# Channel-mix matmul taken directly from the fp32 operands for every tile, with the high/low split pipeline, its buffers and semaphores removed and the Pool loop and warm-up table rewritten

A Trainium2 kernel in raw Bass, reviewed for correctness before it was run.

## The reference

~~~python
import numpy as np
import jax
import jax.numpy as jnp
def _softmax(x, axis=-1):
    return jax.nn.softmax(x, axis=axis)
def _gelu(x):
    return jax.nn.gelu(x, approximate=True)
def _silu(x):
    return jax.nn.silu(x)
def _sigmoid(x):
    return jax.nn.sigmoid(x)
def _layernorm(x, axis=-1, eps=1e-05):
    m = jnp.mean(x, axis=axis, keepdims=True)
    v = jnp.var(x, axis=axis, keepdims=True)
    return (x - m) / jnp.sqrt(v + eps)
def _scatter_add(tgt, idx, src, axis=0):
    return tgt.at[idx].add(src)
def _segment_sum(src, seg, n):
    return jax.ops.segment_sum(src, seg, n)
kernel_name = 'mk_adaln_ffn_d1_seqx_r8_947eaa'
def setup_inputs(seed: int=0):
    np.random.seed(seed)
    _w = jnp.asarray
    def _rec_inputs():
        import jax
        import jax.numpy as jnp
        _rk = jax.random.key(seed)
        x = -0.000125 + 0.9999 * jax.random.normal(jax.random.fold_in(_rk, 1), (128, 32, 512), jnp.float32)
        _lenS = 32 - jax.random.randint(jax.random.fold_in(_rk, 7), (128,), 0, max(1, 32 // 4) + 1, jnp.int32)
        _lenS2 = 32 - jax.random.randint(jax.random.fold_in(_rk, 8), (128,), 0, max(1, 32 // 4) + 1, jnp.int32)
        cond_128 = 0.0061147 + 1.02565 * jax.random.normal(jax.random.fold_in(_rk, 11), (128, 128), jnp.float32)
        return (x, cond_128)
    x, cond_128 = _rec_inputs()
    def _L0_cond_setup():
        import jax, jax.numpy as jnp
        import numpy as np
        K = 8
        T = 1.0
        D_EMBD = 128
        IN_C = 32
        OUT_C = 32
        BS = 32
        H = 512
        HID = 128
        key = jax.random.key(seed)
        ks = jax.random.split(key, 10)
        s = lambda fan_in: 1.0 / np.sqrt(fan_in)
        return {'x': jax.random.normal(ks[0], (BS, IN_C, H), dtype=jnp.float32), 'embedding': jax.random.normal(ks[1], (BS, D_EMBD), dtype=jnp.float32), 'W0': jax.random.normal(ks[2], (D_EMBD, HID), dtype=jnp.float32) * s(D_EMBD), 'b0': jnp.zeros((HID,), dtype=jnp.float32), 'W1': jax.random.normal(ks[3], (HID, HID), dtype=jnp.float32) * s(HID), 'b1': jnp.zeros((HID,), dtype=jnp.float32), 'W2': jax.random.normal(ks[4], (HID, K), dtype=jnp.float32) * s(HID), 'b2': jnp.zeros((K,), dtype=jnp.float32), 'weight': jax.random.normal(ks[5], (K, OUT_C, IN_C, 1), dtype=jnp.float32) * s(IN_C), 'bias_k': jax.random.normal(ks[6], (K, OUT_C), dtype=jnp.float32) * 0.1}
    _L0_cond_all = _L0_cond_setup()
    _L0_cond_in = {k: v for k, v in _L0_cond_all.items() if k in ('W0', 'b0', 'W1', 'b1', 'W2', 'b2', 'weight', 'bias_k')}
    del _L0_cond_all
    def _L0_ffn_setup():
        import jax, jax.numpy as jnp
        import numpy as np
        B, S, D, O, R, E = (4, 256, 512, 512, 16, 8)
        SCALING = 32.0 / 16.0
        key = jax.random.key(seed)
        ks = jax.random.split(key, 7)
        x = jax.random.normal(ks[0], (B, S, D), dtype=jnp.float32)
        W_base = jax.random.normal(ks[1], (O, D), dtype=jnp.float32) * 0.02
        b_base = jnp.zeros((O,), dtype=jnp.float32)
        A_w = jax.random.normal(ks[2], (R, D), dtype=jnp.float32) * 0.02
        B_w = jax.random.normal(ks[3], (O, R), dtype=jnp.float32) * 0.02
        router_w = jax.random.normal(ks[4], (E, D), dtype=jnp.float32) * 0.02
        cores = jax.random.normal(ks[5], (E, R, R), dtype=jnp.float32)
        return {'x': x, 'W_base': W_base, 'b_base': b_base, 'A_w': A_w, 'B_w': B_w, 'router_w': router_w, 'cores': cores}
    _L0_ffn_all = _L0_ffn_setup()
    _L0_ffn_in = {k: v for k, v in _L0_ffn_all.items() if k in ('W_base', 'b_base', 'A_w', 'B_w', 'router_w', 'cores')}
    del _L0_ffn_all
    return {'x': x, 'cond_128': cond_128, 'L0_cond_W0': _L0_cond_in['W0'], 'L0_cond_b0': _L0_cond_in['b0'], 'L0_cond_W1': _L0_cond_in['W1'], 'L0_cond_b1': _L0_cond_in['b1'], 'L0_cond_W2': _L0_cond_in['W2'], 'L0_cond_b2': _L0_cond_in['b2'], 'L0_cond_weight': _L0_cond_in['weight'], 'L0_cond_bias_k': _L0_cond_in['bias_k'], 'L0_ffn_W_base': _L0_ffn_in['W_base'], 'L0_ffn_b_base': _L0_ffn_in['b_base'], 'L0_ffn_A_w': _L0_ffn_in['A_w'], 'L0_ffn_B_w': _L0_ffn_in['B_w'], 'L0_ffn_router_w': _L0_ffn_in['router_w'], 'L0_ffn_cores': _L0_ffn_in['cores']}
def reference(x, cond_128, L0_cond_W0, L0_cond_b0, L0_cond_W1, L0_cond_b1, L0_cond_W2, L0_cond_b2, L0_cond_weight, L0_cond_bias_k, L0_ffn_W_base, L0_ffn_b_base, L0_ffn_A_w, L0_ffn_B_w, L0_ffn_router_w, L0_ffn_cores):
    import jax
    import jax.numpy as jnp
    def _L0_cond_ref(x, embedding, W0, b0, W1, b1, W2, b2, weight, bias_k):
        import jax, jax.numpy as jnp
        import numpy as np
        K = 8
        T = 1.0
        D_EMBD = 128
        IN_C = 32
        OUT_C = 32
        BS = 32
        H = 512
        HID = 128
        h = jax.nn.gelu(embedding @ W0 + b0, approximate=False)
        h = jax.nn.gelu(h @ W1 + b1, approximate=False)
        att = jax.nn.softmax((h @ W2 + b2) / T, axis=-1)
        agg_w = jnp.einsum('bk,koi->boi', att, weight[..., 0])
        agg_b = att @ bias_k
        out = jnp.einsum('boi,bih->boh', agg_w, x) + agg_b[:, :, None]
        return out
    def _L0_ffn_ref(x, W_base, b_base, A_w, B_w, router_w, cores):
        import jax, jax.numpy as jnp
        import numpy as np
        B, S, D, O, R, E = (4, 256, 512, 512, 16, 8)
        SCALING = 32.0 / 16.0
        result = jnp.einsum('bsd,od->bso', x, W_base) + b_base
        ax = jnp.einsum('bsd,rd->bsr', x, A_w)
        probs = jax.nn.softmax(jnp.einsum('bsd,ed->bse', x, router_w), axis=-1)
        per_expert = jnp.einsum('bsr,erq->bseq', ax, cores)
        mixed = jnp.einsum('bseq,bse->bsq', per_expert, probs)
        result = result + jnp.einsum('bsr,or->bso', mixed, B_w) * SCALING
        return result
    x = x + _L0_ffn_ref(_L0_cond_ref(x, cond_128, L0_cond_W0, L0_cond_b0, L0_cond_W1, L0_cond_b1, L0_cond_W2, L0_cond_b2, L0_cond_weight, L0_cond_bias_k), L0_ffn_W_base, L0_ffn_b_base, L0_ffn_A_w, L0_ffn_B_w, L0_ffn_router_w, L0_ffn_cores)
    return x
_drawn_inputs = setup_inputs
def setup_inputs(seed=0):
    import zlib
    import numpy as np
    out = dict(_drawn_inputs(seed))
    spreads = {'L0_cond_b0': (0.0, 0.8),
     'L0_cond_b1': (0.0, 0.683),
     'L0_cond_b2': (0.0, 0.648),
     'L0_ffn_b_base': (0.0, 0.1)}
    factors = {'L0_cond_bias_k': 3.347, 'L0_ffn_router_w': 8.0}
    for name, (base, spread) in spreads.items():
        noise = np.random.default_rng([zlib.crc32(name.encode()), seed]).standard_normal(out[name].shape)
        drawn = base * np.exp(spread * noise) if base else spread * noise
        out[name] = jnp.asarray(drawn.astype(out[name].dtype))
    for name, factor in factors.items():
        out[name] = (out[name] * factor).astype(out[name].dtype)
    return out
~~~

## The kernel before

This version passed the check below.

~~~python
from contextlib import ExitStack
import concourse.bass as bass
from concourse import mybir
F32 = mybir.dt.float32
F32R = mybir.dt.float32r
ALU = mybir.AluOpType
ACT = mybir.ActivationFunctionType
AX_X = mybir.AxisListType.X
P = 128
GROUP = 8
WARM = (9, 3, 2, 9, 4, 4, 0, 4)
def adaln_ffn(nc, x, cond, W0, b0, W1, b1, W2, b2, weight, bias_k, W_base, b_base, A_w, B_w,
              router_w, cores, out):
    BATCH, CH, D = x.shape
    KC = W2.shape[1]
    O = W_base.shape[0]
    E, R, _ = cores.shape
    SPT = P // CH
    TILES = BATCH * CH // P
    GROUPS = TILES // GROUP
    DC = D // P
    OH = O // 2
    SM = R + E
    COLS = (OH + SM, OH)
    SCALING = 2.0
    KW, KB = KC * CH * CH // P, KC * CH // P
    AC = 8
    STACK = 3 * KC
    assert E * R == P and O % 2 == 0 and D % P == 0 and TILES % GROUP == 0 and BATCH == P
    HIGH, MIDDLE, LOW, BIAS = 0, 32, 64, 96
    UNSPLIT = 4
    YBUFS = 4
    NBIAS = 5
    x_t = x.rearrange("(g j s) c d -> g j (s c) d", j=GROUP, s=SPT)
    out_t = out.rearrange("(g j s) c d -> g j (s c) d", j=GROUP, s=SPT)
    with ExitStack() as ctx:
        def sb(name, shape, dt=F32):
            return ctx.enter_context(nc.sbuf_tensor(name, shape, dt))
        def ps(name, shape):
            return ctx.enter_context(nc.psum_tensor(name, shape, F32))
        def sem(name):
            return ctx.enter_context(nc.semaphore(name))
        ident = sb("ident", [P, P])
        ones_r = sb("ones_r", [P, P], F32R)
        gelu_one = sb("gelu_one", [P, 1])
        cond_sb = sb("cond_sb", [P, P])
        condT = sb("condT", [P, P])
        W0_sb = sb("W0_sb", [P, P])
        W1_sb = sb("W1_sb", [P, P])
        W2_sb = sb("W2_sb", [P, KC])
        b0_col = sb("b0_col", [P, 1])
        b1_col = sb("b1_col", [P, 1])
        b2_bc = sb("b2_bc", [P, KC])
        h1T = sb("h1T", [P, P])
        h2T = sb("h2T", [P, P])
        clog = sb("clog", [P, KC])
        cnmax = sb("cnmax", [P, 1])
        cexp = sb("cexp", [P, KC])
        csum = sb("csum", [P, 1])
        crinv = sb("crinv", [P, 1])
        att = sb("att", [P, KC])
        att_h = sb("att_h", [P, KC], F32R)
        att3 = sb("att3", [P, 3, KC])
        attS = sb("attS", [STACK, P], F32R)
        kw = sb("kw", [P, KW])
        kw_h = sb("kw_h", [P, KW], F32R)
        kw_l = sb("kw_l", [P, KW], F32R)
        kb = sb("kb", [P, KB])
        kb_h = sb("kb_h", [P, KB], F32R)
        kb_l = sb("kb_l", [P, KB], F32R)
        kwS = sb("kwS", [STACK, CH + 1, CH], F32R)
        ablk = sb("ablk", [P, TILES, SPT, CH])
        aggb_hl = sb("aggb_hl", [P, 2, CH], F32R)
        aggb_col = sb("aggb_col", [P, TILES])
        bias_rows = sb("bias_rows", [P, TILES * P])
        Wb_sb = sb("Wb_sb", [P, O // P, D])
        ar_sb = sb("ar_sb", [SM, D])
        Bw_sb = sb("Bw_sb", [P, O // P, R])
        bb_row = sb("bb_row", [1, O])
        cores_sb = sb("cores_sb", [P, R])
        WT_h = sb("WT_h", [P, DC, 2, COLS[0]], F32R)
        WT_l = sb("WT_l", [P, DC, 2, COLS[0]], F32R)
        wsum_s = sb("wsum_s", [P, SM])
        wsum_parts = sb("wsum_parts", [P, O // P, DC])
        scrap = sb("scrap", [P, O // P, P])
        scrap_ar = sb("scrap_ar", [SM, D])
        wsum_col = sb("wsum_col", [P, O // P])
        wsum_a = sb("wsum_a", [SM, 1])
        wsum_hl = sb("wsum_hl", [O // P, 2, P], F32R)
        bb_hl = sb("bb_hl", [1, 2, O], F32R)
        core_h = sb("core_h", [P, BIAS], F32R)
        core_l = sb("core_l", [P, BIAS], F32R)
        tail_w = sb("tail_w", [P, O], F32R)
        x_sb = sb("x_sb", [P, GROUP, D])
        x_h = sb("x_h", [P, 2, D], F32R)
        x_l = sb("x_l", [P, 2, D], F32R)
        ablk_h = sb("ablk_h", [P, 2, P], F32R)
        ablk_l = sb("ablk_l", [P, 2, P], F32R)
        yT_h = sb("yT_h", [P, YBUFS, DC, P], F32R)
        yT_l = sb("yT_l", [P, YBUFS, DC, P], F32R)
        small = sb("small", [P, SM])
        nmax = sb("nmax", [P, 1])
        eprob = sb("eprob", [P, E])
        esum = sb("esum", [P, 1])
        rinv = sb("rinv", [P, 1])
        z = sb("z", [P, E, R])
        zT_h = sb("zT_h", [P, P], F32R)
        zT_l = sb("zT_l", [P, P], F32R)
        tail_s = sb("tail_s", [P, 2, P], F32R)
        out_sb = sb("out_sb", [P, GROUP, O])
        pm = [ps("pm0", [P, 2, 512]), ps("pm1", [P, 2, 512])]
        pq = ps("pq", [P, 2, 512])
        px = ps("px", [P, 512])
        pz = ps("pz", [P, 512])
        agg_banks = [pq[:], pm[1][:], pm[0][:], pq[:]]
        w_banks = [pm[0][:, 0], pm[0][:, 1], pm[1][:, 0], pm[1][:, 1]]
        arT = pz[:, P:P + DC * SM]
        bwT = pm[1][0:R, 1]
        wsumT = pm[1][0:O // P, 0, 0:P]
        wsum_bc = pz[:, 0:SM]
        def pm_of(g, j):
            return pq if last_tile(g, j) else pm[j % 2]
        def pzT(g, j):
            return (px if last_tile(g, j) else pz)[:, 0:P]
        def pmT(g, j):
            return (px if last_tile(g, j) else pz)[0:BIAS, P:2 * P]
        def yT_bank(g, j):
            return pq[:, 1] if is_tile(g, j, 1) else px[:]
        ld_cond, ld_w0, ld_w1, ld_w2 = sem("ld_cond"), sem("ld_w0"), sem("ld_w1"), sem("ld_w2")
        ld_b0, ld_b1, ld_b2, ld_kw, ld_kb = sem("ld_b0"), sem("ld_b1"), sem("ld_b2"), sem("ld_kw"), sem("ld_kb")
        ld_ar, ld_bw, ld_bb = sem("ld_ar"), sem("ld_bw"), sem("ld_bb")
        ld_wb = [sem(f"ld_wb{k}") for k in range(DC)]
        ld_cores = sem("ld_cores")
        ld_x = [sem(f"ld_x{j}") for j in range(GROUP)]
        stored = [sem(f"stored{j}") for j in range(GROUP)]
        rows_back = sem("rows_back")
        tail_rows = sem("tail_rows")
        ones_set, zeros_set, ablk_zero_d, ablk_zero_p = (
            sem("ones_set"), sem("zeros_set"), sem("ablk_zero_d"), sem("ablk_zero_p"))
        ident_ok, tail_s_set = sem("ident_ok"), sem("tail_s_set")
        condT_ps, condT_ok = sem("condT_ps"), sem("condT_ok")
        h1_ps, h1_ok, h2_ps, h2_ok = sem("h1_ps"), sem("h1_ok"), sem("h2_ps"), sem("h2_ok")
        clog_ps, clog_ok, cnmax_ok, cexp_ok = sem("clog_ps"), sem("clog_ok"), sem("cnmax_ok"), sem("cexp_ok")
        crinv_ok, att_ok, att3_ok, attT_ps, attS_ok = (
            sem("crinv_ok"), sem("att_ok"), sem("att3_ok"), sem("attT_ps"), sem("attS_ok"))
        kw_h_ok, kw_l_ok, kwS_back = sem("kw_h_ok"), sem("kw_l_ok"), sem("kwS_back")
        kb_h_ok, kb_l_ok, kbS_back = sem("kb_h_ok"), sem("kb_l_ok"), sem("kbS_back")
        aggw_ps, ablk_a, ablk_d = sem("aggw_ps"), sem("ablk_a"), sem("ablk_d")
        aggb_ps, aggb_hl_ok, aggb_col_ok = sem("aggb_ps"), sem("aggb_hl_ok"), sem("aggb_col_ok")
        arT_ps, arT_h_ok, arT_l_ok = sem("arT_ps"), sem("arT_h_ok"), sem("arT_l_ok")
        wT_ps, wT_h_ok, wT_l_ok = sem("wT_ps"), sem("wT_h_ok"), sem("wT_l_ok")
        wsum_parts_ok, wsum_last_ok, wsum_a_ok, wsum_col_ok, wsum_ps = (
            sem("wsum_parts_ok"), sem("wsum_last_ok"), sem("wsum_a_ok"), sem("wsum_col_ok"), sem("wsum_ps"))
        wsum_h_ok, wsum_l_ok, wsum_s_ok = sem("wsum_h_ok"), sem("wsum_l_ok"), sem("wsum_s_ok")
        bb_h_ok, bb_l_ok = sem("bb_h_ok"), sem("bb_l_ok")
        bwT_ps, bwT_h_ok, bwT_l_ok = sem("bwT_ps"), sem("bwT_h_ok"), sem("bwT_l_ok")
        core_h_ok, core_l_ok = sem("core_h_ok"), sem("core_l_ok")
        mix_h_ok, x_l_ok, mix_l_ok = sem("mix_h_ok"), sem("x_l_ok"), sem("mix_l_ok")
        yT_ps, yT_h_ok = sem("yT_ps"), sem("yT_h_ok")
        yT_l_ok, y0_l_ok = sem("yT_l_ok"), sem("y0_l_ok")
        u_ps = sem("u_ps")
        small_ok, nmax_ok, eprob_ok, rinv_ok, z_ok = (
            sem("small_ok"), sem("nmax_ok"), sem("eprob_ok"), sem("rinv_ok"), sem("z_ok"))
        zT_ps, zT_h_ok, zT_l_ok = sem("zT_ps"), sem("zT_h_ok"), sem("zT_l_ok")
        mT_ps, mT_h_ok, mT_l_ok = sem("mT_ps"), sem("mT_h_ok"), sem("mT_l_ok")
        brow_ok = sem("brow_ok")
        tail_ps = [sem("tail_ps0"), sem("tail_ps1")]
        final_ok = [sem("final_ok0"), sem("final_ok1")]
        block = ctx.enter_context(nc.Block())
        def tile_of(g, j):
            return g * GROUP + j
        def nth_of_parity(g, j):
            return g * (GROUP // 2) + j // 2
        def wait_past(eng, semaphore, n):
            if not (isinstance(n, int) and n <= 0):
                eng.wait_ge(semaphore, n)
        def back(g, j, n):
            return (g, j - n) if j >= n else (g - 1, j - n + GROUP)
        def ahead(g, j, n):
            return (g, j + n) if j + n < GROUP else (g + 1, j + n - GROUP)
        def real(g, j):
            return not isinstance(g, int) or 0 <= tile_of(g, j) < TILES
        def is_tile(g, j, t):
            return isinstance(g, int) and tile_of(g, j) == t
        def is_split(g, j):
            return not isinstance(g, int) or UNSPLIT <= tile_of(g, j) < TILES
        def ablk_of(g, j):
            return ablk[:, bass.ds(tile_of(g, j), 1), :, :].rearrange("p t s o -> p (t s o)")
        def first(g, j):
            return is_tile(g, j, 0)
        def last_tile(g, j):
            return is_tile(g, j, TILES - 1)
        def run(eng, step, closing=None):
            for j in range(GROUP):
                step(0, j)
            with eng.Fori(1, GROUPS - 1) as g:
                for j in range(GROUP):
                    step(g, j)
            for j in range(GROUP - 2 if closing else GROUP):
                step(GROUPS - 1, j)
            if closing:
                closing(*((GROUPS - 1, GROUP - n) for n in (3, 2, 1)))
        @block.sync
        def _(sp):
            def load_wb(k):
                sp.dma_start(Wb_sb[:, :, k * P:(k + 1) * P],
                             W_base[:, k * P:(k + 1) * P].rearrange("(c p) d -> p c d", p=P)).then_inc(ld_wb[k], 16)
            def stack_kw(n, part):
                sp.dma_start(kwS[n * KC:(n + 1) * KC, 0:CH, :].bitcast(F32), part[:].bitcast(F32)).then_inc(kwS_back, 16)
            def stack_kb(n, part):
                sp.dma_start(kwS[n * KC:(n + 1) * KC, CH, :].bitcast(F32), part[:].bitcast(F32)).then_inc(kbS_back, 16)
            def load_x(g, j):
                sp.dma_start(x_sb[:, j, :], x_t[g, j]).then_inc(ld_x[j], 16)
            sp.dma_start(cond_sb[:], cond).then_inc(ld_cond, 16)
            sp.dma_start(W0_sb[:], W0).then_inc(ld_w0, 16)
            sp.dma_start(kw[:], weight.rearrange("k (h o) i one -> (k h) (o i one)", h=P // KC)).then_inc(ld_kw, 16)
            sp.dma_start(W1_sb[:], W1).then_inc(ld_w1, 16)
            load_wb(0)
            sp.wait_ge(kw_h_ok, 1)
            stack_kw(0, kw_h)
            stack_kw(1, kw_h)
            sp.wait_ge(kw_l_ok, 1)
            stack_kw(2, kw_l)
            load_wb(1)
            load_wb(2)
            load_wb(3)
            load_x(0, 0)
            load_x(0, 1)
            sp.wait_ge(kb_h_ok, 1)
            stack_kb(0, kb_h)
            stack_kb(1, kb_h)
            sp.wait_ge(kb_l_ok, 1)
            stack_kb(2, kb_l)
            load_x(0, 2)
            load_x(0, 3)
            sp.wait_ge(aggb_hl_ok, 2)
            for r, part in enumerate((0, 1, 0)):
                sp.dma_start(bias_rows[BIAS + r:BIAS + r + 1, :],
                             aggb_hl[:, part, :].bitcast(F32)).then_inc(rows_back, 16)
            sp.wait_ge(zeros_set, 1)
            sp.wait_ge(bb_l_ok, 1)
            sp.dma_start(tail_w[BIAS + 3:BIAS + NBIAS, :].bitcast(F32),
                         bb_hl[:].rearrange("p r o -> p (r o)").bitcast(F32)).then_inc(tail_rows, 16)
            load_x(0, 4)
            sp.wait_ge(wsum_h_ok, 1)
            sp.wait_ge(wsum_l_ok, 1)
            for r, part in enumerate((0, 0, 1)):
                sp.dma_start(tail_w[BIAS + r:BIAS + r + 1, :].bitcast(F32),
                             wsum_hl[:, part, :].bitcast(F32)).then_inc(tail_rows, 16)
            for j in range(5, GROUP):
                load_x(0, j)
            def store(g, j):
                n = nth_of_parity(g, j)
                if last_tile(g, j):
                    for h in range(2):
                        cols = slice(h * OH, (h + 1) * OH)
                        sp.wait_ge(final_ok[j % 2], n + h + 1)
                        sp.dma_start(out_t[g, j][:, cols], out_sb[:, j, cols]).then_inc(stored[j], 16)
                else:
                    sp.wait_ge(final_ok[j % 2], n + 1)
                    sp.dma_start(out_t[g, j], out_sb[:, j, :]).then_inc(stored[j], 16)
            def step(g, j):
                if real(g, j):
                    store(g, j)
                    if real(g + 1, j):
                        sp.wait_ge(yT_ps, tile_of(g, j) + 1)
                        load_x(g + 1, j)
            run(sp, step)
            for j in range(GROUP):
                sp.wait_ge(stored[j], 16 * (GROUPS + (1 if j == GROUP - 1 else 0)))
        @block.gpsimd
        def _(pool):
            pool.memset(ident[:], 0.0).then_inc(ident_ok, 1)
            pool.wait_ge(ident_ok, 1)
            pool.affine_select(out=ident[:], in_=ident[:], compare_op=ALU.not_equal, fill=1.0, base=0,
                               pattern=[[-1, P]], channel_multiplier=1).then_inc(ident_ok, 1)
            pool.dma_start(b0_col[:], b0.unsqueeze(1)).then_inc(ld_b0, 16)
            pool.dma_start(b1_col[:], b1.unsqueeze(1)).then_inc(ld_b1, 16)
            pool.dma_start(W2_sb[:], W2).then_inc(ld_w2, 16)
            pool.dma_start(b2_bc[:], b2.unsqueeze(0).to_broadcast([P, KC])).then_inc(ld_b2, 16)
            pool.dma_start(kb[:], bias_k.rearrange("k (h o) -> (k h) o", h=P // KC)).then_inc(ld_kb, 16)
            pool.wait_ge(ident_ok, 2)
            pool.memset(ablk[:, TILES // 2:TILES], 0.0).then_inc(ablk_zero_p, 1)
            pool.dma_start(ar_sb[0:R, :], A_w).then_inc(ld_ar, 16)
            pool.dma_start(ar_sb[R:SM, :], router_w).then_inc(ld_ar, 16)
            pool.dma_start(Bw_sb[:], B_w.rearrange("(c p) r -> p c r", p=P)).then_inc(ld_bw, 16)
            pool.dma_start(bb_row[:], b_base.unsqueeze(0)).then_inc(ld_bb, 16)
            pool.dma_start(cores_sb[:], cores.rearrange("e r q -> (e r) q")).then_inc(ld_cores, 16)
            pool.wait_ge(ablk_zero_p, 1)
            pool.memset(core_h[:].bitcast(F32), 0.0)
            pool.memset(core_l[:].bitcast(F32), 0.0)
            pool.memset(tail_w[:].bitcast(F32), 0.0).then_inc(zeros_set, 1)
            pool.wait_ge(zeros_set, 1)
            pool.memset(tail_s[BIAS:P].bitcast(F32), 1.0).then_inc(tail_s_set, 1)
            pool.wait_ge(tail_s_set, 1)
            pool.wait_ge(ld_bb, 16)
            pool.tensor_copy(bb_hl[0:1, 0, :], bb_row[:]).then_inc(bb_h_ok, 1)
            pool.wait_ge(bb_h_ok, 1)
            pool.tensor_tensor(bb_hl[0:1, 1, :], bb_row[:], bb_hl[0:1, 0, :].bitcast(F32),
                               ALU.subtract).then_inc(bb_l_ok, 1)
            pool.wait_ge(bb_l_ok, 1)
            pool.wait_ge(rows_back, 16 * 3)
            def bias_rows_of(g, j):
                m = tile_of(g, j)
                par = j % 2
                if is_split(*ahead(g, j, 2)):
                    pool.wait_ge(mix_l_ok, m + 3 - UNSPLIT)
                else:
                    wait_past(pool, brow_ok, m)
                wait_past(pool, tail_ps[par], 2 * nth_of_parity(g, j))
                pool.tensor_copy(tail_s[BIAS:BIAS + 3, par, :],
                                 bias_rows[BIAS:BIAS + 3, bass.ds(m * P, P)]).then_inc(brow_ok, 1)
            def low_mix(g, j):
                par = j % 2
                n = tile_of(g, j) + 1 - UNSPLIT
                pool.wait_ge(mix_h_ok, n)
                pool.tensor_tensor(x_l[:, par, :], x_sb[:, j, :], x_h[:, par, :].bitcast(F32),
                                   ALU.subtract).then_inc(x_l_ok, 1)
                pool.wait_ge(x_l_ok, n)
                pool.tensor_tensor(ablk_l[:, par, :], ablk_of(g, j), ablk_h[:, par, :].bitcast(F32),
                                   ALU.subtract).then_inc(mix_l_ok, 1)
            def step(g, j):
                bias_rows_of(g, j)
                if is_split(*ahead(g, j, 3)):
                    pool.wait_ge(brow_ok, tile_of(g, j) + 1)
                    low_mix(*ahead(g, j, 3))
            run(pool, step)
        @block.tensor
        def _(pe):
            def mix(g, j):
                t = tile_of(g, j)
                if is_split(g, j):
                    pe.wait_ge(mix_l_ok, t + 1 - UNSPLIT)
                else:
                    pe.wait_ge(ld_x[j], 16 * (g + 1))
                if not is_tile(g, j, 1):
                    wait_past(pe, yT_l_ok, t - 1)
                par = j % 2
                if is_split(g, j):
                    terms = [(x_h[:, par], ablk_h[:, par]), (x_h[:, par], ablk_l[:, par]), (x_l[:, par], ablk_h[:, par])]
                else:
                    terms = [(x_sb[:, j], ablk_of(g, j))]
                for k in range(DC):
                    for n, (stationary, moving) in enumerate(terms):
                        last = pe.matmul(yT_bank(g, j)[:, k * P:(k + 1) * P], stationary[:, k * P:(k + 1) * P], moving,
                                         start=(n == 0), stop=(n == len(terms) - 1))
                last.then_inc(yT_ps, 1)
            def product(g, j, half, k0=0, k1=DC):
                par = j % 2
                if half == 0 and not last_tile(g, j):
                    wait_past(pe, final_ok[par], nth_of_parity(g, j))
                for k in range(k0, k1):
                    if first(g, j) and half == 0:
                        pe.wait_ge(y0_l_ok, k // (DC // 2) + 1)
                        pe.wait_ge(wT_l_ok, k + 1)
                    for n, (s, w) in enumerate(((yT_h, WT_h), (yT_h, WT_l), (yT_l, WT_h))):
                        last = pe.matmul(pm_of(g, j)[:, half, 0:COLS[half]], s[:, j % YBUFS, k, :],
                                         w[:, k, half, 0:COLS[half]],
                                         start=(k == 0 and n == 0), stop=(k == DC - 1 and n == 2))
                if half == 0:
                    last.then_inc(u_ps, 1)
            def z_transpose(g, j):
                m = tile_of(g, j)
                pe.wait_ge(z_ok, m + 1)
                pe.transpose(pzT(g, j), z[:].rearrange("p e r -> p (e r)"), ident[:]).then_inc(zT_ps, 1)
            def core_product(g, j):
                pe.wait_ge(zT_l_ok, tile_of(g, j) + 1)
                for n, (s, w) in enumerate(((core_h, zT_h), (core_h, zT_l), (core_l, zT_h))):
                    last = pe.matmul(pmT(g, j), s[:], w[:], start=(n == 0), stop=(n == 2))
                last.then_inc(mT_ps, 1)
            def tail(g, j):
                m = tile_of(g, j)
                par = j % 2
                pe.wait_ge(mT_l_ok, m + 1)
                for half in range(2):
                    pe.matmul(pm_of(g, j)[:, half, 0:OH], tail_s[:, par, :],
                              tail_w[:, half * OH:(half + 1) * OH],
                              start=False, stop=True, skip_group_check=True).then_inc(tail_ps[par], 1)
            def keep_busy(n, bank=pq[:, 0]):
                for _ in range(n):
                    pe.transpose(bank[:, 0:P], ident[:], ident[:])
            def transposes_w(k):
                pe.wait_ge(ld_wb[k], 16)
                for c in range(O // P):
                    last = pe.transpose(w_banks[k][:, c * P:(c + 1) * P],
                                        Wb_sb[:, c, k * P:(k + 1) * P], ident[:])
                last.then_inc(wT_ps, 1)
            pe.wait_ge(ident_ok, 2)
            keep_busy(WARM[0])
            pe.wait_ge(ld_cond, 16)
            pe.transpose(pz[:, 0:P], cond_sb[:], ident[:]).then_inc(condT_ps, 1)
            keep_busy(WARM[1])
            pe.wait_ge(ld_w0, 16)
            pe.wait_ge(condT_ok, 1)
            pe.matmul(pz[:, P:2 * P], W0_sb[:], condT[:], start=True, stop=True).then_inc(h1_ps, 1)
            keep_busy(WARM[2])
            pe.wait_ge(ld_w1, 16)
            pe.wait_ge(h1_ok, 1)
            pe.matmul(pz[:, 0:P], W1_sb[:], h1T[:], start=True, stop=True).then_inc(h2_ps, 1)
            keep_busy(WARM[7])
            pe.wait_ge(ld_w2, 16)
            pe.wait_ge(h2_ok, 1)
            pe.matmul(pz[:, P:P + KC], h2T[:], W2_sb[:], start=True, stop=True).then_inc(clog_ps, 1)
            transposes_w(0)
            keep_busy(WARM[3])
            pe.wait_ge(att3_ok, 2)
            pe.transpose(pz[0:STACK, 0:P], att3[:].rearrange("p n k -> p (n k)"), ident[:]).then_inc(attT_ps, 1)
            transposes_w(1)
            pe.wait_ge(kwS_back, 16 * 3)
            pe.wait_ge(attS_ok, 1)
            for n, banks in enumerate(agg_banks):
                if n == 2:
                    keep_busy(WARM[4], px)
                    pe.wait_ge(wT_l_ok, 2)
                if n == 3:
                    keep_busy(WARM[5], px)
                    pe.wait_ge(ablk_a, 1)
                for c in range(AC):
                    last = pe.matmul(banks[0:CH, c // 4, (c % 4) * P:(c % 4 + 1) * P], kwS[:, n * AC + c, :], attS[:],
                                     start=True, stop=True)
                last.then_inc(aggw_ps, 1)
            pe.wait_ge(ablk_d, 1)
            transposes_w(2)
            transposes_w(3)
            pe.wait_ge(ld_ar, 32)
            for k in range(DC):
                last = pe.transpose(arT[:, k * SM:(k + 1) * SM], ar_sb[:, k * P:(k + 1) * P], ident[0:SM, 0:SM])
            last.then_inc(arT_ps, 1)
            keep_busy(WARM[6], px)
            pe.wait_ge(ablk_a, 3)
            pe.wait_ge(ablk_d, 2)
            mix(0, 0)
            mix(0, 1)
            pe.wait_ge(arT_l_ok, 1)
            pe.wait_ge(kbS_back, 16 * 3)
            pe.matmul(pz[:, 2 * P:2 * P + CH], attS[:], kwS[:, CH, :], start=True, stop=True)
            pe.matmul(pz[0:CH, 3 * P:4 * P], kwS[:, CH, :], attS[:], start=True, stop=True)
            pe.wait_ge(wsum_a_ok, 1)
            pe.matmul(wsum_bc, wsum_a[:].to_broadcast([SM, P]), ident[0:SM, 0:SM],
                      start=True, stop=True).then_inc(aggb_ps, 1)
            def transposes_bw():
                pe.wait_ge(ld_bw, 16)
                for c in range(O // P):
                    last = pe.transpose(bwT[:, c * P:(c + 1) * P], Bw_sb[:, c, :], ident[:])
                last.then_inc(bwT_ps, 1)
            def column_sums():
                pe.wait_ge(wsum_col_ok, 1)
                pe.transpose(wsumT, wsum_col[:], ident[:]).then_inc(wsum_ps, 1)
            def step(g, j):
                r = back(g, j, 1)
                if first(*r):
                    pe.wait_ge(wsum_l_ok, 1)
                    pe.wait_ge(yT_l_ok, 1)
                product(g, j, 0)
                if first(g, j):
                    transposes_bw()
                if first(*r):
                    pe.wait_ge(core_l_ok, 1)
                if real(*r):
                    core_product(*r)
                mix(*ahead(g, j, 2))
                if first(g, j):
                    column_sums()
                if first(*r):
                    pe.wait_ge(tail_rows, 64)
                if first(*r):
                    pe.wait_ge(bwT_l_ok, 1)
                product(g, j, 1, 0, 1)
                if real(*r):
                    tail(*r)
                product(g, j, 1, 1, DC)
                if first(g, j):
                    pe.wait_ge(aggb_col_ok, SPT)
                z_transpose(g, j)
            def closing(y, a, b):
                product(*a, 0)
                core_product(*y)
                product(*b, 0)
                tail(*y)
                z_transpose(*a)
                product(*a, 1)
                core_product(*a)
                z_transpose(*b)
                product(*b, 1, 0, DC // 2)
                tail(*a)
                core_product(*b)
                product(*b, 1, DC // 2, DC)
                tail(*b)
            run(pe, step, closing)
        @block.scalar
        def _(act):
            def high_yT(g, j):
                act.wait_ge(yT_ps, tile_of(g, j) + 1)
                act.activation(yT_h[:, j % YBUFS].rearrange("p c t -> p (c t)"), yT_bank(g, j), ACT.Copy).then_inc(yT_h_ok, 1)
            def exps(g, j):
                act.wait_ge(nmax_ok, tile_of(g, j) + 1)
                act.activation(eprob[:], small[:, R:SM], ACT.Exp, bias=nmax[:, 0:1],
                               accum_out=esum[:, 0:1]).then_inc(eprob_ok, 1)
            def high_zT(g, j):
                act.wait_ge(zT_ps, tile_of(g, j) + 1)
                act.activation(zT_h[:], pzT(g, j), ACT.Copy).then_inc(zT_h_ok, 1)
            def high_mT(g, j):
                act.wait_ge(mT_ps, tile_of(g, j) + 1)
                wait_past(act, tail_ps[j % 2], 2 * nth_of_parity(g, j))
                act.activation(tail_s[0:BIAS, j % 2, :], pmT(g, j), ACT.Copy).then_inc(mT_h_ok, 1)
            def high_mix(g, j):
                act.wait_ge(ld_x[j], 16 * (g + 1))
                act.activation(x_h[:, j % 2, :], x_sb[:, j, :], ACT.Copy)
                act.activation(ablk_h[:, j % 2, :], ablk_of(g, j), ACT.Copy).then_inc(mix_h_ok, 1)
            def high_w(k):
                act.wait_ge(wT_ps, k + 1)
                act.activation(WT_h[:, k, :, 0:OH], w_banks[k].rearrange("p (h o) -> p h o", h=2),
                               ACT.Copy).then_inc(wT_h_ok, 1)
            def block_diagonal(n, b0=0, b1=2):
                act.wait_ge(aggw_ps, n + 1)
                c0, c1 = n * AC + b0 * AC // 2, n * AC + b1 * AC // 2
                from_ps = agg_banks[n][0:CH, b0:b1].rearrange("p b (c t s) -> p t (b c) s", c=AC // 2, s=SPT)
                for s in range(SPT):
                    last = act.activation(ablk[s * CH:(s + 1) * CH, :, s, c0:c1], from_ps[:, :, :, s],
                                          ACT.Copy)
                last.then_inc(ablk_a, 1)
            act.wait_ge(ones_set, 1)
            act.activation(gelu_one[:], ones_r[:, 0:1].bitcast(F32), ACT.Gelu)
            act.wait_ge(ld_b0, 16)
            act.wait_ge(h1_ps, 1)
            act.activation(h1T[:], pz[:, P:2 * P], ACT.Gelu, bias=b0_col[:, 0:1]).then_inc(h1_ok, 1)
            act.wait_ge(ld_b1, 16)
            act.wait_ge(h2_ps, 1)
            act.activation(h2T[:], pz[:, 0:P], ACT.Gelu, bias=b1_col[:, 0:1]).then_inc(h2_ok, 1)
            act.wait_ge(cnmax_ok, 1)
            act.activation(cexp[:], clog[:], ACT.Exp, bias=cnmax[:, 0:1], accum_out=csum[:, 0:1]).then_inc(cexp_ok, 1)
            high_w(0)
            act.wait_ge(attT_ps, 1)
            act.activation(attS[:], pz[0:STACK, 0:P], ACT.Copy).then_inc(attS_ok, 1)
            high_w(1)
            act.wait_ge(ablk_zero_d, 1)
            act.wait_ge(ablk_zero_p, 1)
            block_diagonal(0)
            block_diagonal(2)
            block_diagonal(3, 0, 1)
            high_w(2)
            high_w(3)
            act.wait_ge(arT_ps, 1)
            act.activation(WT_h[:, :, 0, OH:OH + SM], arT.rearrange("p (c s) -> p c s", c=DC),
                           ACT.Copy).then_inc(arT_h_ok, 1)
            act.activation(scrap_ar[:], ar_sb[:], ACT.Copy,
                           accum_out=wsum_a[:, 0:1]).then_inc(wsum_a_ok, 1)
            high_yT(0, 0)
            high_yT(0, 1)
            act.wait_ge(ld_wb[DC - 1], 16)
            for c in range(O // P):
                act.activation(scrap[:, c, :], Wb_sb[:, c, (DC - 1) * P:DC * P], ACT.Copy,
                               accum_out=wsum_parts[:, c, DC - 1:DC]).then_inc(wsum_last_ok, 1)
            def low_rank_weights():
                act.wait_ge(bwT_ps, 1)
                act.wait_ge(zeros_set, 1)
                for row in (HIGH, MIDDLE):
                    act.activation(tail_w[row:row + R, :], bwT, ACT.Copy,
                                   scale=SCALING).then_inc(bwT_h_ok, 1)
                act.wait_ge(ld_cores, 16)
                act.activation(core_h[:].rearrange("p (n c) -> p n c", n=3)[:, :, 0:R],
                               cores_sb[:].unsqueeze(1).to_broadcast([P, 3, R]), ACT.Copy).then_inc(core_h_ok, 1)
            def step(g, j):
                r = back(g, j, 1)
                if real(*r):
                    high_zT(*r)
                if is_split(*ahead(g, j, 3)):
                    high_mix(*ahead(g, j, 3))
                if real(*r):
                    high_mT(*r)
                exps(g, j)
                if first(g, j):
                    act.wait_ge(wsum_ps, 1)
                    act.activation(wsum_hl[:, 0, :], wsumT, ACT.Copy).then_inc(wsum_h_ok, 1)
                high_yT(*ahead(g, j, 2))
                if first(g, j):
                    low_rank_weights()
            def closing(y, a, b):
                high_zT(*y)
                high_mT(*y)
                exps(*a)
                high_zT(*a)
                exps(*b)
                high_mT(*a)
                high_zT(*b)
                high_mT(*b)
            run(act, step, closing)
        @block.vector
        def _(dve):
            def low(out_, whole, high):
                return dve.tensor_tensor(out_, whole, high.bitcast(F32), ALU.subtract)
            def low_yT(g, j):
                dve.wait_ge(yT_h_ok, tile_of(g, j) + 1)
                low(yT_l[:, j % YBUFS].rearrange("p c t -> p (c t)"), yT_bank(g, j),
                    yT_h[:, j % YBUFS].rearrange("p c t -> p (c t)")).then_inc(yT_l_ok, 1)
            def small_columns(g, j):
                m = tile_of(g, j)
                wait_past(dve, z_ok, m)
                dve.wait_ge(u_ps, m + 1)
                dve.scalar_tensor_tensor(out=small[:], in0=wsum_s[:], scalar=aggb_col[:, bass.ds(m, 1)],
                                         in1=pm_of(g, j)[:, 0, OH:OH + SM],
                                         op0=ALU.mult, op1=ALU.add).then_inc(small_ok, 1)
                dve.wait_ge(small_ok, m + 1)
                dve.tensor_reduce(nmax[:], small[:, R:SM], AX_X, ALU.max, negate=True).then_inc(nmax_ok, 1)
            def routed(g, j):
                m = tile_of(g, j)
                dve.wait_ge(eprob_ok, m + 1)
                dve.reciprocal(rinv[:], esum[:]).then_inc(rinv_ok, 1)
                wait_past(dve, zT_ps, m)
                dve.wait_ge(rinv_ok, m + 1)
                dve.scalar_tensor_tensor(out=z[:], in0=small[:, 0:R].unsqueeze(1).to_broadcast([P, E, R]),
                                         scalar=rinv[:, 0:1], in1=eprob[:].unsqueeze(2).to_broadcast([P, E, R]),
                                         op0=ALU.mult, op1=ALU.mult).then_inc(z_ok, 1)
            def low_zT(g, j):
                dve.wait_ge(zT_h_ok, tile_of(g, j) + 1)
                low(zT_l[:], pzT(g, j), zT_h[:]).then_inc(zT_l_ok, 1)
            def low_mT(g, j):
                dve.wait_ge(brow_ok, tile_of(g, j) + 1)
                dve.wait_ge(mT_h_ok, tile_of(g, j) + 1)
                low(tail_s[MIDDLE:MIDDLE + R, j % 2, :], pmT(g, j)[MIDDLE:MIDDLE + R, :],
                    tail_s[MIDDLE:MIDDLE + R, j % 2, :]).then_inc(mT_l_ok, 1)
            def final(g, j):
                par = j % 2
                n = nth_of_parity(g, j)
                wait_past(dve, stored[j], 16 * g)
                if last_tile(g, j):
                    for h in range(2):
                        cols = slice(h * OH, (h + 1) * OH)
                        dve.wait_ge(tail_ps[par], 2 * n + h + 1)
                        dve.tensor_tensor(out_sb[:, j, cols], pm_of(g, j)[:, h, 0:OH], x_sb[:, j, cols],
                                          ALU.add).then_inc(final_ok[par], 1)
                else:
                    dve.wait_ge(tail_ps[par], 2 * (n + 1))
                    dve.tensor_tensor(out_sb[:, j, :].rearrange("p (h o) -> p h o", h=2), pm_of(g, j)[:, :, 0:OH],
                                      x_sb[:, j, :].rearrange("p (h o) -> p h o", h=2),
                                      ALU.add).then_inc(final_ok[par], 1)
            def low_w(k):
                dve.wait_ge(wT_h_ok, k + 1)
                low(WT_l[:, k, :, 0:OH], w_banks[k].rearrange("p (h o) -> p h o", h=2),
                    WT_h[:, k, :, 0:OH]).then_inc(wT_l_ok, 1)
            def sum_w(k):
                dve.wait_ge(ld_wb[k], 16)
                dve.tensor_reduce(wsum_parts[:, :, k], Wb_sb[:, :, k * P:(k + 1) * P], AX_X,
                                  ALU.add).then_inc(wsum_parts_ok, 1)
            def block_diagonal(n, b0=0, b1=2):
                dve.wait_ge(aggw_ps, n + 1)
                c0, c1 = n * AC + b0 * AC // 2, n * AC + b1 * AC // 2
                from_ps = agg_banks[n][0:CH, b0:b1].rearrange("p b (c t s) -> p t (b c) s", c=AC // 2, s=SPT)
                for s in range(SPT):
                    last = dve.tensor_copy(ablk[s * CH:(s + 1) * CH, :, s, c0:c1], from_ps[:, :, :, s])
                last.then_inc(ablk_d, 1)
            dve.memset(ones_r[:].bitcast(F32), 1.0).then_inc(ones_set, 1)
            dve.memset(ablk[:, 0:TILES // 2], 0.0).then_inc(ablk_zero_d, 1)
            dve.wait_ge(condT_ps, 1)
            dve.tensor_copy(condT[:], pz[:, 0:P]).then_inc(condT_ok, 1)
            dve.wait_ge(ld_kw, 16)
            dve.tensor_copy(kw_h[:], kw[:]).then_inc(kw_h_ok, 1)
            dve.wait_ge(kw_h_ok, 1)
            low(kw_l[:], kw[:], kw_h[:]).then_inc(kw_l_ok, 1)
            sum_w(0)
            dve.wait_ge(ld_b2, 16)
            dve.wait_ge(clog_ps, 1)
            dve.tensor_tensor(clog[:], pz[:, P:P + KC], b2_bc[:], ALU.add).then_inc(clog_ok, 1)
            dve.wait_ge(clog_ok, 1)
            dve.tensor_reduce(cnmax[:], clog[:], AX_X, ALU.max, negate=True).then_inc(cnmax_ok, 1)
            dve.wait_ge(cexp_ok, 1)
            dve.reciprocal(crinv[:], csum[:]).then_inc(crinv_ok, 1)
            dve.wait_ge(crinv_ok, 1)
            dve.tensor_scalar(att_h[:], cexp[:], crinv[:, 0:1], None, ALU.mult).then_inc(att_ok, 1)
            dve.tensor_scalar(att[:], cexp[:], crinv[:, 0:1], None, ALU.mult).then_inc(att_ok, 1)
            dve.wait_ge(att_ok, 2)
            dve.tensor_copy(att3[:, 0::2, :], att_h[:].bitcast(F32).unsqueeze(1).to_broadcast([P, 2, KC])
                            ).then_inc(att3_ok, 1)
            low(att3[:, 1, :], att[:], att_h[:]).then_inc(att3_ok, 1)
            low_w(0)
            dve.wait_ge(ld_kb, 16)
            dve.tensor_copy(kb_h[:], kb[:]).then_inc(kb_h_ok, 1)
            dve.wait_ge(kb_h_ok, 1)
            low(kb_l[:], kb[:], kb_h[:]).then_inc(kb_l_ok, 1)
            sum_w(1)
            low_w(1)
            dve.wait_ge(ablk_zero_d, 1)
            dve.wait_ge(ablk_zero_p, 1)
            block_diagonal(1)
            sum_w(2)
            block_diagonal(3, 1, 2)
            low_w(2)
            low_w(3)
            dve.wait_ge(arT_h_ok, 1)
            low(WT_l[:, :, 0, OH:OH + SM], arT.rearrange("p (c s) -> p c s", c=DC),
                WT_h[:, :, 0, OH:OH + SM]).then_inc(arT_l_ok, 1)
            dve.wait_ge(yT_h_ok, 1)
            for c in (0, DC // 2):
                low(yT_l[:, 0, c:c + DC // 2].rearrange("p c t -> p (c t)"), px[:, c * P:(c + DC // 2) * P],
                    yT_h[:, 0, c:c + DC // 2].rearrange("p c t -> p (c t)")).then_inc(y0_l_ok, 1)
            dve.wait_ge(aggb_ps, 1)
            dve.tensor_copy(aggb_hl[:, 0, :], pz[:, 2 * P:2 * P + CH]).then_inc(aggb_hl_ok, 1)
            dve.wait_ge(aggb_hl_ok, 1)
            low(aggb_hl[:, 1, :], pz[:, 2 * P:2 * P + CH], aggb_hl[:, 0, :]).then_inc(aggb_hl_ok, 1)
            for s in range(SPT):
                dve.tensor_copy(aggb_col[s * CH:(s + 1) * CH, :],
                                pz[0:CH, 3 * P:4 * P].rearrange("p (t s) -> p s t", s=SPT)[:, s, :]
                                ).then_inc(aggb_col_ok, 1)
            dve.tensor_copy(wsum_s[:], wsum_bc).then_inc(wsum_s_ok, 1)
            low_yT(0, 1)
            dve.wait_ge(wsum_parts_ok, DC - 1)
            dve.wait_ge(wsum_last_ok, O // P)
            dve.tensor_reduce(wsum_col[:], wsum_parts[:], AX_X, ALU.add).then_inc(wsum_col_ok, 1)
            dve.wait_ge(wsum_s_ok, 1)
            dve.wait_ge(aggb_col_ok, SPT)
            def low_rank_weights():
                dve.wait_ge(bwT_h_ok, 2)
                dve.scalar_tensor_tensor(out=tail_w[LOW:LOW + R, :], in0=bwT, scalar=SCALING,
                                         in1=tail_w[HIGH:HIGH + R, :].bitcast(F32),
                                         op0=ALU.mult, op1=ALU.subtract).then_inc(bwT_l_ok, 1)
                dve.wait_ge(core_h_ok, 1)
                low(core_l[:, 0:R], cores_sb[:], core_h[:, 0:R])
                for row in (MIDDLE, LOW):
                    last = low(core_l[:, row:row + R], cores_sb[:], core_h[:, 0:R])
                last.then_inc(core_l_ok, 1)
            def step(g, j):
                r = back(g, j, 1)
                if real(*r):
                    low_zT(*r)
                small_columns(g, j)
                if real(*r):
                    low_mT(*r)
                if first(g, j):
                    dve.wait_ge(wsum_h_ok, 1)
                    low(wsum_hl[:, 1, :], wsumT, wsum_hl[:, 0, :]).then_inc(wsum_l_ok, 1)
                routed(g, j)
                if real(*r):
                    final(*r)
                low_yT(*ahead(g, j, 2))
                if first(g, j):
                    low_rank_weights()
            def closing(y, a, b):
                low_zT(*y)
                small_columns(*a)
                low_mT(*y)
                routed(*a)
                small_columns(*b)
                low_zT(*a)
                routed(*b)
                final(*y)
                low_mT(*a)
                low_zT(*b)
                final(*a)
                low_mT(*b)
                final(*b)
            run(dve, step, closing)
_INS = ['x', 'cond_128', 'L0_cond_W0', 'L0_cond_b0', 'L0_cond_W1', 'L0_cond_b1', 'L0_cond_W2', 'L0_cond_b2',
        'L0_cond_weight', 'L0_cond_bias_k', 'L0_ffn_W_base', 'L0_ffn_b_base', 'L0_ffn_A_w', 'L0_ffn_B_w',
        'L0_ffn_router_w', 'L0_ffn_cores']
def kernel(**inputs):
    import numpy as _np
    import concourse.bacc as _bacc
    from concourse import mybir as _mybir
    from concourse.bass_utils import run_bass_kernel_spmd as _run
    nc = _bacc.Bacc("TRN2", target_bir_lowering=False, num_devices=1)
    arrays, args = {}, []
    for name in _INS:
        a = _np.ascontiguousarray(inputs[name])
        arrays[f"in_{name}_dram"] = a
        args.append(nc.dram_tensor(f"in_{name}_dram", a.shape, _mybir.dt.from_np(a.dtype), kind="ExternalInput").ap())
    out = nc.dram_tensor("out_0_dram", inputs['x'].shape, _mybir.dt.float32, kind="ExternalOutput").ap()
    adaln_ffn(nc, *args, out)
    r = _run(nc, [arrays], core_ids=[0])
    return r.results[0]["out_0_dram"]
~~~

## The change

The per-sample channel mix used fp32 operands for the first four tiles. For the rest it used three float32r products, prepared by ScalarE (`high_mix`) and Pool (`low_mix`). This version multiplies `x_sb` by the resident block-diagonal `ablk` in fp32 for all 32 tiles, so the split buffers, three semaphores and two engine stages disappear. Pool is left with only the bias rows and runs them in a plain loop over groups 1 to 3. The warm-up counts become a table keyed by name with the same values.

~~~diff
--- before.py
+++ after.py
@@ -7,9 +7,9 @@
 ACT = mybir.ActivationFunctionType
 AX_X = mybir.AxisListType.X
 P = 128
 GROUP = 8
-WARM = (9, 3, 2, 9, 4, 4, 0, 4)
+WARM = {"start": 9, "condT": 3, "h1": 2, "h2": 4, "clog": 9, "agg2": 4, "agg3": 4}
 def adaln_ffn(nc, x, cond, W0, b0, W1, b1, W2, b2, weight, bias_k, W_base, b_base, A_w, B_w,
               router_w, cores, out):
     BATCH, CH, D = x.shape
     KC = W2.shape[1]
@@ -27,9 +27,8 @@
     AC = 8
     STACK = 3 * KC
     assert E * R == P and O % 2 == 0 and D % P == 0 and TILES % GROUP == 0 and BATCH == P
     HIGH, MIDDLE, LOW, BIAS = 0, 32, 64, 96
-    UNSPLIT = 4
     YBUFS = 4
     NBIAS = 5
     x_t = x.rearrange("(g j s) c d -> g j (s c) d", j=GROUP, s=SPT)
     out_t = out.rearrange("(g j s) c d -> g j (s c) d", j=GROUP, s=SPT)
@@ -91,12 +90,8 @@
         core_h = sb("core_h", [P, BIAS], F32R)
         core_l = sb("core_l", [P, BIAS], F32R)
         tail_w = sb("tail_w", [P, O], F32R)
         x_sb = sb("x_sb", [P, GROUP, D])
-        x_h = sb("x_h", [P, 2, D], F32R)
-        x_l = sb("x_l", [P, 2, D], F32R)
-        ablk_h = sb("ablk_h", [P, 2, P], F32R)
-        ablk_l = sb("ablk_l", [P, 2, P], F32R)
         yT_h = sb("yT_h", [P, YBUFS, DC, P], F32R)
         yT_l = sb("yT_l", [P, YBUFS, DC, P], F32R)
         small = sb("small", [P, SM])
         nmax = sb("nmax", [P, 1])
@@ -154,9 +149,8 @@
         wsum_h_ok, wsum_l_ok, wsum_s_ok = sem("wsum_h_ok"), sem("wsum_l_ok"), sem("wsum_s_ok")
         bb_h_ok, bb_l_ok = sem("bb_h_ok"), sem("bb_l_ok")
         bwT_ps, bwT_h_ok, bwT_l_ok = sem("bwT_ps"), sem("bwT_h_ok"), sem("bwT_l_ok")
         core_h_ok, core_l_ok = sem("core_h_ok"), sem("core_l_ok")
-        mix_h_ok, x_l_ok, mix_l_ok = sem("mix_h_ok"), sem("x_l_ok"), sem("mix_l_ok")
         yT_ps, yT_h_ok = sem("yT_ps"), sem("yT_h_ok")
         yT_l_ok, y0_l_ok = sem("yT_l_ok"), sem("y0_l_ok")
         u_ps = sem("u_ps")
         small_ok, nmax_ok, eprob_ok, rinv_ok, z_ok = (
@@ -181,12 +175,8 @@
         def real(g, j):
             return not isinstance(g, int) or 0 <= tile_of(g, j) < TILES
         def is_tile(g, j, t):
             return isinstance(g, int) and tile_of(g, j) == t
-        def is_split(g, j):
-            return not isinstance(g, int) or UNSPLIT <= tile_of(g, j) < TILES
-        def ablk_of(g, j):
-            return ablk[:, bass.ds(tile_of(g, j), 1), :, :].rearrange("p t s o -> p (t s o)")
         def first(g, j):
             return is_tile(g, j, 0)
         def last_tile(g, j):
             return is_tile(g, j, TILES - 1)
@@ -205,11 +195,13 @@
             def load_wb(k):
                 sp.dma_start(Wb_sb[:, :, k * P:(k + 1) * P],
                              W_base[:, k * P:(k + 1) * P].rearrange("(c p) d -> p c d", p=P)).then_inc(ld_wb[k], 16)
             def stack_kw(n, part):
-                sp.dma_start(kwS[n * KC:(n + 1) * KC, 0:CH, :].bitcast(F32), part[:].bitcast(F32)).then_inc(kwS_back, 16)
+                sp.dma_start(kwS[n * KC:(n + 1) * KC, 0:CH, :].bitcast(F32),
+                             part[:].bitcast(F32)).then_inc(kwS_back, 16)
             def stack_kb(n, part):
-                sp.dma_start(kwS[n * KC:(n + 1) * KC, CH, :].bitcast(F32), part[:].bitcast(F32)).then_inc(kbS_back, 16)
+                sp.dma_start(kwS[n * KC:(n + 1) * KC, CH, :].bitcast(F32),
+                             part[:].bitcast(F32)).then_inc(kbS_back, 16)
             def load_x(g, j):
                 sp.dma_start(x_sb[:, j, :], x_t[g, j]).then_inc(ld_x[j], 16)
             sp.dma_start(cond_sb[:], cond).then_inc(ld_cond, 16)
             sp.dma_start(W0_sb[:], W0).then_inc(ld_w0, 16)
@@ -302,49 +294,28 @@
             pool.wait_ge(rows_back, 16 * 3)
             def bias_rows_of(g, j):
                 m = tile_of(g, j)
                 par = j % 2
-                if is_split(*ahead(g, j, 2)):
-                    pool.wait_ge(mix_l_ok, m + 3 - UNSPLIT)
-                else:
-                    wait_past(pool, brow_ok, m)
+                wait_past(pool, brow_ok, m)
                 wait_past(pool, tail_ps[par], 2 * nth_of_parity(g, j))
                 pool.tensor_copy(tail_s[BIAS:BIAS + 3, par, :],
                                  bias_rows[BIAS:BIAS + 3, bass.ds(m * P, P)]).then_inc(brow_ok, 1)
-            def low_mix(g, j):
-                par = j % 2
-                n = tile_of(g, j) + 1 - UNSPLIT
-                pool.wait_ge(mix_h_ok, n)
-                pool.tensor_tensor(x_l[:, par, :], x_sb[:, j, :], x_h[:, par, :].bitcast(F32),
-                                   ALU.subtract).then_inc(x_l_ok, 1)
-                pool.wait_ge(x_l_ok, n)
-                pool.tensor_tensor(ablk_l[:, par, :], ablk_of(g, j), ablk_h[:, par, :].bitcast(F32),
-                                   ALU.subtract).then_inc(mix_l_ok, 1)
-            def step(g, j):
-                bias_rows_of(g, j)
-                if is_split(*ahead(g, j, 3)):
-                    pool.wait_ge(brow_ok, tile_of(g, j) + 1)
-                    low_mix(*ahead(g, j, 3))
-            run(pool, step)
+            for j in range(GROUP):
+                bias_rows_of(0, j)
+            with pool.Fori(1, GROUPS) as g:
+                for j in range(GROUP):
+                    bias_rows_of(g, j)
         @block.tensor
         def _(pe):
             def mix(g, j):
                 t = tile_of(g, j)
-                if is_split(g, j):
-                    pe.wait_ge(mix_l_ok, t + 1 - UNSPLIT)
-                else:
-                    pe.wait_ge(ld_x[j], 16 * (g + 1))
+                pe.wait_ge(ld_x[j], 16 * (g + 1))
                 if not is_tile(g, j, 1):
                     wait_past(pe, yT_l_ok, t - 1)
-                par = j % 2
-                if is_split(g, j):
-                    terms = [(x_h[:, par], ablk_h[:, par]), (x_h[:, par], ablk_l[:, par]), (x_l[:, par], ablk_h[:, par])]
-                else:
-                    terms = [(x_sb[:, j], ablk_of(g, j))]
+                moving = ablk[:, bass.ds(t, 1), :, :].rearrange("p t s o -> p (t s o)")
                 for k in range(DC):
-                    for n, (stationary, moving) in enumerate(terms):
-                        last = pe.matmul(yT_bank(g, j)[:, k * P:(k + 1) * P], stationary[:, k * P:(k + 1) * P], moving,
-                                         start=(n == 0), stop=(n == len(terms) - 1))
+                    last = pe.matmul(yT_bank(g, j)[:, k * P:(k + 1) * P], x_sb[:, j, k * P:(k + 1) * P], moving,
+                                     start=True, stop=True)
                 last.then_inc(yT_ps, 1)
             def product(g, j, half, k0=0, k1=DC):
                 par = j % 2
                 if half == 0 and not last_tile(g, j):
@@ -385,36 +356,36 @@
                     last = pe.transpose(w_banks[k][:, c * P:(c + 1) * P],
                                         Wb_sb[:, c, k * P:(k + 1) * P], ident[:])
                 last.then_inc(wT_ps, 1)
             pe.wait_ge(ident_ok, 2)
-            keep_busy(WARM[0])
+            keep_busy(WARM["start"])
             pe.wait_ge(ld_cond, 16)
             pe.transpose(pz[:, 0:P], cond_sb[:], ident[:]).then_inc(condT_ps, 1)
-            keep_busy(WARM[1])
+            keep_busy(WARM["condT"])
             pe.wait_ge(ld_w0, 16)
             pe.wait_ge(condT_ok, 1)
             pe.matmul(pz[:, P:2 * P], W0_sb[:], condT[:], start=True, stop=True).then_inc(h1_ps, 1)
-            keep_busy(WARM[2])
+            keep_busy(WARM["h1"])
             pe.wait_ge(ld_w1, 16)
             pe.wait_ge(h1_ok, 1)
             pe.matmul(pz[:, 0:P], W1_sb[:], h1T[:], start=True, stop=True).then_inc(h2_ps, 1)
-            keep_busy(WARM[7])
+            keep_busy(WARM["h2"])
             pe.wait_ge(ld_w2, 16)
             pe.wait_ge(h2_ok, 1)
             pe.matmul(pz[:, P:P + KC], h2T[:], W2_sb[:], start=True, stop=True).then_inc(clog_ps, 1)
             transposes_w(0)
-            keep_busy(WARM[3])
+            keep_busy(WARM["clog"])
             pe.wait_ge(att3_ok, 2)
             pe.transpose(pz[0:STACK, 0:P], att3[:].rearrange("p n k -> p (n k)"), ident[:]).then_inc(attT_ps, 1)
             transposes_w(1)
             pe.wait_ge(kwS_back, 16 * 3)
             pe.wait_ge(attS_ok, 1)
             for n, banks in enumerate(agg_banks):
                 if n == 2:
-                    keep_busy(WARM[4], px)
+                    keep_busy(WARM["agg2"], px)
                     pe.wait_ge(wT_l_ok, 2)
                 if n == 3:
-                    keep_busy(WARM[5], px)
+                    keep_busy(WARM["agg3"], px)
                     pe.wait_ge(ablk_a, 1)
                 for c in range(AC):
                     last = pe.matmul(banks[0:CH, c // 4, (c % 4) * P:(c % 4 + 1) * P], kwS[:, n * AC + c, :], attS[:],
                                      start=True, stop=True)
@@ -425,9 +396,8 @@
             pe.wait_ge(ld_ar, 32)
             for k in range(DC):
                 last = pe.transpose(arT[:, k * SM:(k + 1) * SM], ar_sb[:, k * P:(k + 1) * P], ident[0:SM, 0:SM])
             last.then_inc(arT_ps, 1)
-            keep_busy(WARM[6], px)
             pe.wait_ge(ablk_a, 3)
             pe.wait_ge(ablk_d, 2)
             mix(0, 0)
             mix(0, 1)
@@ -490,9 +460,10 @@
         @block.scalar
         def _(act):
             def high_yT(g, j):
                 act.wait_ge(yT_ps, tile_of(g, j) + 1)
-                act.activation(yT_h[:, j % YBUFS].rearrange("p c t -> p (c t)"), yT_bank(g, j), ACT.Copy).then_inc(yT_h_ok, 1)
+                act.activation(yT_h[:, j % YBUFS].rearrange("p c t -> p (c t)"), yT_bank(g, j),
+                               ACT.Copy).then_inc(yT_h_ok, 1)
             def exps(g, j):
                 act.wait_ge(nmax_ok, tile_of(g, j) + 1)
                 act.activation(eprob[:], small[:, R:SM], ACT.Exp, bias=nmax[:, 0:1],
                                accum_out=esum[:, 0:1]).then_inc(eprob_ok, 1)
@@ -502,12 +473,8 @@
             def high_mT(g, j):
                 act.wait_ge(mT_ps, tile_of(g, j) + 1)
                 wait_past(act, tail_ps[j % 2], 2 * nth_of_parity(g, j))
                 act.activation(tail_s[0:BIAS, j % 2, :], pmT(g, j), ACT.Copy).then_inc(mT_h_ok, 1)
-            def high_mix(g, j):
-                act.wait_ge(ld_x[j], 16 * (g + 1))
-                act.activation(x_h[:, j % 2, :], x_sb[:, j, :], ACT.Copy)
-                act.activation(ablk_h[:, j % 2, :], ablk_of(g, j), ACT.Copy).then_inc(mix_h_ok, 1)
             def high_w(k):
                 act.wait_ge(wT_ps, k + 1)
                 act.activation(WT_h[:, k, :, 0:OH], w_banks[k].rearrange("p (h o) -> p h o", h=2),
                                ACT.Copy).then_inc(wT_h_ok, 1)
@@ -563,11 +530,8 @@
             def step(g, j):
                 r = back(g, j, 1)
                 if real(*r):
                     high_zT(*r)
-                if is_split(*ahead(g, j, 3)):
-                    high_mix(*ahead(g, j, 3))
-                if real(*r):
                     high_mT(*r)
                 exps(g, j)
                 if first(g, j):
                     act.wait_ge(wsum_ps, 1)
~~~

## The check

The check is the build for the chip, then a run in the instruction-level simulator with its race detector on. The run must end, and the outputs must be finite and agree with the reference within bounds. The ways it can end:

A. it passes
B. a data race: two accesses to the same memory (SBUF, PSUM or DRAM) that nothing orders, a PSUM bank conflict among them
C. a semaphore race: a wait that different increments can meet, or an increment or clear that is not ordered with a wait and can change what the wait sees
D. deadlock or hang: instructions wait on each other for ever, whether the build finds the cycle, the simulator stops, or the run times out
E. NaN or inf turns up in an output or on the way
F. wrong values: finite, but they differ from the reference by more than the check allows
G. a read of memory that was never written or still holds another tile's data, or an access out of bounds
H. the build refuses the kernel: no space, an operand or instruction that the hardware rules do not allow, or a check of the builder such as low-precision accumulation
I. the chip stops the program with an error

## The review, before the run

The sizes are TILES = 32, GROUP = 8, GROUPS = 4, DC = 4 and SPT = 4. The main question is whether the removed chain ScalarE → Pool → PE carried an ordering that something else still relies on.

**`x_sb`, load to read.** PE now waits `pe.wait_ge(ld_x[j], 16 * (g + 1))` on every tile. Step (0,6) mixes tile (1,0) and waits for 32, and `load_x(1, 0)` supplies the second 16. Inside the loop, j = 6 and 7 go to `(g + 1, 0)` and `(g + 1, 1)` and wait for 16·(g+2), which is the right count. DVE `final` reads `x_sb` without its own load wait. It waits `tail_ps`, which PE raises after the mix of that tile, so the load is ordered before it.

**`x_sb`, read to reload.** SP waits `final_ok` in `store`, then `yT_ps >= tile + 1`, then issues `load_x(g + 1, j)`. PE and DVE are the only readers left, and both are covered. Each `ld_x[j]` has one load in flight, because `yT_ps` implies PE already saw the previous 16.

**`ablk`.** PE now reads all 32 tiles of it. Writes end before `mix(0, 0)`: ScalarE raises `ablk_a` three times (banks 0, 2, half of 3) and DVE raises `ablk_d` twice (bank 1, half of 3). PE waits for 3 and 2. Both writers waited for the two zero-fills. Nothing writes `ablk` later.

**`px`.** `mix(t)` waits `yT_l_ok >= t - 1`. Tile 0 raises `y0_l_ok` instead, so `low_yT(t-1)` brings the count to exactly t-1. Tile 2 waits for 1, and DVE finishes tile 0's two halves before that. Tile 1 uses `pq[:, 1]` after bank 3 has been drained. PE, ScalarE and DVE therefore do not meet on this bank.

**`yT_h`/`yT_l`, four buffers.** `high_yT(t)` waits for `mix(t)`, which PE issues after `product(t-4)`. `product(t)` follows `mix(t+1)`, which waited `yT_l_ok >= t`. Tile 31 is covered by `core_product` of tile 29, because DVE ran `low_yT(31)` before that `low_zT`.

**`tail_s` bias rows.** Pool waits `brow_ok >= m` and `tail_ps[par] >= 2 * nth_of_parity`, so both halves of tail m-2 are done before the overwrite. DVE waits `brow_ok >= m + 1` before raising `mT_l_ok`, and PE waits for that. The old `mix_l_ok` wait only restated Pool's own progress.

**Pool loop.** `Fori(1, GROUPS - 1)` in `run` is followed by group GROUPS-1, so the end is exclusive. `Fori(1, GROUPS)` covers groups 1, 2 and 3, for 8 + 24 = 32 increments of `brow_ok`. The largest slice ends at 31·128 + 128 = 4096, the width of `bias_rows`. The other engines make two trips, but no barrier ties the loops together.

**ScalarE step.** `high_zT` and `high_mT` now sit under one `if real(*r)`. `high_mT` waits on PE, which waits on DVE `low_zT`, which waits on the preceding `high_zT`; there is no cycle. PE no longer waits for Pool in the mix, so that dependence is removed.

**`small`, `eprob`, `z`, `pz`.** Their guards `z_ok`, `eprob_ok`, `zT_ps`, `zT_l_ok` and `mT_l_ok` are untouched and never used the removed semaphores.

**Leftovers and warm-up.** No use of `is_split`, `ablk_of`, `UNSPLIT`, `mix_*` or `x_h` remains. The warm-up values match their old places: 9, 3, 2, 4, 9, 4, 4. The removed call had count 0.

**Numerics and PSUM.** Tiles 0 to 3 already used this fp32 product with four start/stop column blocks in one bank. The Trainium skill's "PSUM — Partial Sum Buffer" page says a starting matmul clears bits and not data, so earlier blocks survive. Precision should not worsen.

**Least trusted place.** `ablk[:, bass.ds(t, 1), :, :]` is now a matmul moving operand at a register-held address. PE previously used it only with constant t. The same slice and rearrange built on ScalarE and Pool with a loop variable, PE already evaluates loop expressions in its waits, and the start is always a multiple of 512 bytes. A builder refusal or register shortage is the remaining doubt.

Chances: A 92%, B 2%, C 1%, D 1%, E 0.5%, F 1%, G 0.5%, H 1.5%, I 0.5%.

Forecast: A

## The result

The version passed the check.

## Why

No earlier try and no run with a part left out is shown. The explanation rests on the two passing versions and on counting through the code. Each slip named below is not run.

**Reading `x_sb` directly.** Before the change, PE reached later tiles through `mix_l_ok`. Behind that stood ScalarE's own load wait in `high_mix`. With that chain gone, `pe.wait_ge(ld_x[j], 16 * (g + 1))` must hold for every tile, and it does. In group 0 the steps at j = 6 and 7 mix tiles (1,0) and (1,1) and wait for 32, which only the second load of the slot supplies. A wait left at 16 would let PE read the old rows while the new load may be in flight.

The reload cannot stall PE for ever. PE mixes tile 8 in its step for tile 6. SP's `load_x(1, 0)` needs `final` of tile 0, which DVE runs in its step for tile 1.

**Reloading `x_sb`.** SP waits `final_ok` inside `store`, then `sp.wait_ge(yT_ps, tile_of(g, j) + 1)`, then loads. DVE and PE are the only readers left, and these two waits cover them. With neither wait, the load could overwrite rows still being read.

**`ablk` for all 32 tiles.** Before `mix(0, 0)` stand `pe.wait_ge(ablk_a, 3)` and `pe.wait_ge(ablk_d, 2)`. ScalarE raises `ablk_a` three times and DVE raises `ablk_d` twice. Nothing writes the buffer afterwards, so one pair of waits serves every tile.

**The `px` bank.** `wait_past(pe, yT_l_ok, t - 1)` keeps tile t, from tile 2 on, out of the bank until `low_yT` of tile t - 1 is done. Tile 0 counts on `y0_l_ok` instead, so `low_yT(t-1)` brings `yT_l_ok` to exactly t - 1. The change leaves this line alone. From tile 3 on it is not the only cover: `core_product` of tile t - 3 stands before `mix(t)` and waits for a `low_zT` that DVE runs after `low_yT(t-1)`.

**The Pool loop.** The first loop makes 8 increments of `brow_ok`. `pool.Fori(1, GROUPS)` covers groups 1 to 3 and makes 24 more, 32 in all. `run` uses the bound `GROUPS - 1` and then unrolls the last group.

If that bound had been copied without the unrolled group, Pool would end after tile 23 with `brow_ok` at 24. DVE calls `low_mT` of tile 24 in its step for tile 25 and waits there for 25. PE's `tail` of tile 24 would then wait for an `mT_l_ok` that never comes.

**Pool's remaining waits.** The removed wait on `mix_l_ok` named Pool's own earlier output, so `wait_past(pool, brow_ok, m)` can stand in for it. Reuse of the rows is guarded by `tail_ps[par]` reaching `2 * nth_of_parity(g, j)`. That means both halves of tail m - 2 are done.

**Address and numbers.** In the loop, the moving operand comes from `ablk[:, bass.ds(t, 1), :, :]` with a loop variable. Each tile is 4 · 32 fp32 values, so every start is a multiple of 512 bytes from the buffer's own start. The passing check shows that the build takes this form. Tiles 0 to 3 already used the same fp32 product in the passing version before.

The evidence does not give the error margin or the run time. It also does not show how the registers for the address were allotted.

## On a chip

The pass does not show the new version's speed on a chip, nor whether the warm-up transposes still help. The Trainium skill's "TensorE: Matmul & The Clock Gate" page describes a free-running activity window whose phase differs between runs. The orderings themselves rest on the semaphore lines in the code and on each engine's program order, and nothing shown reports a chip run.

## The review in hindsight

The forecast of A was right. The deciding step was the question the review opened with: whether the removed chain from ScalarE through Pool to PE carried an order that something else still used. It answered this buffer by buffer. It noted that "The old `mix_l_ok` wait only restated Pool's own progress", and that PE now takes the load wait itself with the right count in the wrapped steps.

The count of `Fori(1, GROUPS)` against `run`'s bound also mattered, because the two loops look alike and have different ends. The review worked it out as 8 + 24 = 32 increments.

It placed its least trust in the register-held moving operand. That was reasonable, since the earlier PE code used only constant tiles there, and the build accepted it.

One gap is real but small. The review matched the counts of `ld_x` but did not write out that the reload always comes in time: SP's load of tile 8 depends on `final` of tile 0, and PE needs that load only in its step for tile 6. The conclusion does not change.

## What to carry to other kernels

When a staging step between a load and its consumer is removed, list every wait that step performed, and check that the consumer now waits for the load itself with the right count on wrapped indices. Then check that the reload of the buffer waits for the new set of readers. When a shared loop helper is replaced by a plain loop, count the increments over all trips against the largest wait, because the helper may have unrolled the first or last group.
